# A change to a kernel

A Trainium2 kernel in raw Bass. Each change is traced through the code before it is run; then its result is given, and at the end why.

## The inputs

From the reference program:

~~~python
kernel_name = 'mk_gps_d1_gnn_r32_1caf4e'
~~~

The reference program's inputs, by name, type and shape:

~~~text
x: float32 [3125, 256]
src: int32 [50000]
dst: int32 [50000]
edge_attr_128: float32 [50000, 128]
L0_gnn_W_edge: float32 [128, 256]
L0_gnn_b_edge: float32 [256]
L0_gnn_W1: float32 [256, 256]
L0_gnn_b1: float32 [256]
L0_gnn_W2: float32 [256, 256]
L0_gnn_b2: float32 [256]
L0_gnn_eps: float32 []
L0_gnn_gamma: float32 [256]
L0_gnn_beta: float32 [256]
L0_mix_Wq: float32 [256, 256]
L0_mix_Wkv: float32 [512, 256]
L0_mix_Wproj: float32 [256, 256]
L0_mix_bproj: float32 [256]
L0_ffn_Wr: float32 [256, 8]
L0_ffn_br: float32 [8]
L0_ffn_ln_g: float32 [8, 256]
L0_ffn_ln_b: float32 [8, 256]
L0_ffn_W1: float32 [8, 256, 1024]
L0_ffn_b1: float32 [8, 1024]
L0_ffn_W2: float32 [8, 1024, 256]
L0_ffn_b2: float32 [8, 256]
~~~

## The kernel

This version passes the check below. Parts that the changes do not touch are left out, as marked.

~~~python
import concourse.bass as bass
from concourse import mybir
from contextlib import ExitStack
F32 = mybir.dt.float32
F32R = mybir.dt.float32r
I32 = mybir.dt.int32
ALU = mybir.AluOpType
ACT = mybir.ActivationFunctionType
AX = mybir.AxisListType
PE = mybir.EngineType.PE
DVE = mybir.EngineType.DVE
ACT_ENGINE = mybir.EngineType.Activation
POOL = mybir.EngineType.Pool
P = 128
NODES, DIM = 3125, 256
EDGES, EDGE_DIM = 50000, 128
EXPERTS, HIDDEN = 8, 1024
HEAD_DIM = 32
HALVES = DIM // P
TILE = 125
TILES = NODES // TILE
CHUNK_TILES = 5
CHUNKS = TILES // CHUNK_TILES
GT = 6
GROUP = GT * P
GROUPS = -(-EDGES // GROUP)
TAIL = EDGES - (GROUPS - 1) * GROUP
PAIRS = GT // 2
PIECES = 4
TAIL_ROWS = -(-TAIL // GT)
DEN0 = 2 * TILES + 1
NB = 2
WINDOW = P
WINDOWS = -(-NODES // WINDOW)
COLS = 448
COL_CHUNKS = -(-NODES // COLS)
NODES_PAD = COLS * COL_CHUNKS
H_COLS = NODES_PAD + WINDOW
SLOTS = (2 * NODES + EXPERTS * (P - 1)) // P
LIST = P // 2
MAIN = SLOTS - 4
# ... lines 42 to 48 stand in the diff
L2_STEPS = 10
# ... lines 50 to 56 stand in the diff
    def __call__(self, ins):
        self.n += 1
        ins.then_inc(self.sem, 1)
        self.eng.wait_ge(self.sem, self.base + self.n)
def build(nc, a, out):
    with ExitStack() as ctx:
        def sb(name, shape, dt=F32):
            return ctx.enter_context(nc.sbuf_tensor(name, shape, dt))
        def sem(name):
            return ctx.enter_context(nc.semaphore(name))
        node_table = nc.dram_tensor("node_table", [NODES, DIM], F32).ap()
        token_table = nc.dram_tensor("token_table", [NODES, DIM], F32).ap()
        split_table = nc.dram_tensor("split_table", [EXPERTS, P, 2 * W_COLS], F32).ap()
        def next_offset():
            return -(-nc.sbuf_base // 32) * 32
        hT_offset = next_offset()
        hT = sb("hT", [P, HALVES, H_COLS])
        qT = sb("qT", [P, HALVES, NODES_PAD])
        xs = sb("xs", [P, TILES, DIM])
        work_offset = next_offset()
        work = sb("work", [P, 9216])
        wts_offset = next_offset()
        wts = sb("wts", [P, 10752])
        stage_offset = next_offset()
        stage = sb("stage", [P, W_PIECE])
        def view(t, lo, *dims):
            n = 1
            for d in dims:
                n *= d
            v = t[:, lo:lo + n]
            if len(dims) == 2:
                v = v.rearrange("p (a b) -> p a b", b=dims[1])
            if len(dims) == 3:
                v = v.rearrange("p (a b c) -> p a b c", b=dims[1], c=dims[2])
            return v
        ea = view(work, 0, 2, GT, EDGE_DIM)
        xg_work = view(work, 1536, 2, GT, DIM)
        xg = [xg_work[:, 0], xg_work[:, 1]]
        msg = view(work, 4608, 2, GT, DIM)
        onehot = view(work, 7680, 2, GT, P)
        table_stage = view(work, 1536, 2, CHUNK_TILES, DIM)
        w_natural = view(work, 6144, 8, DIM)
        z1 = view(work, 0, 2, HALVES, COLS)
        y_cur = view(work, 0, 2, HALVES, CHUNK_TILES * TILE)
        xn_cur = view(work, 2560, 2, CHUNK_TILES, DIM)
        xnT = view(work, 5120, 4 * CHUNK_TILES, TILE).rearrange("p (u t h) c -> p u t h c", u=2, h=HALVES)
        ob = view(work, 6400, 2, 2 * CHUNK_TILES, P)
        oa = view(work, 0, 2, 2 * CHUNK_TILES, P)
        rt = view(work, 0, 6, TILES, EXPERTS)
        oh = work[:, 5120:5120 + 4 * CHUNK_TILES * LIST].rearrange("p (u s t c) -> p u s t c", u=2, s=2, t=CHUNK_TILES)
        tok = view(work, 0, TOKS, DIM)
        xeT = view(work, 1024, 2, HALVES, P)
        hid = view(work, 1536, 2, HIDDEN)
        ys = view(work, 3584, YS, DIM)
        raw = [wts[:, u * W_PIECE:(u + 1) * W_PIECE] for u in range(2)]
        raw_hi = [nc.alloc_sbuf_tensor_at(f"raw_hi{u}", [P, W_PIECE], F32R, offset=wts_offset + 4 * (2 + u) * W_PIECE)
                  for u in range(2)]
        raw_lo = [nc.alloc_sbuf_tensor_at(f"raw_lo{u}", [P, W_PIECE], F32R, offset=o)
                  for u, o in enumerate((wts_offset + 4 * 4 * W_PIECE, stage_offset))]
        bias = view(wts, 5376, 2, HIDDEN + DIM)
        wsplit = nc.alloc_sbuf_tensor_at("wsplit", [P, 2, 2 * W_COLS], F32R, offset=hT_offset)
        xeT_hi = nc.alloc_sbuf_tensor_at("xeT_hi", [P, 2, HALVES, P], F32R, offset=work_offset + 4 * 5120)
        xeT_lo = nc.alloc_sbuf_tensor_at("xeT_lo", [P, 2, HALVES, P], F32R, offset=work_offset + 4 * 5632)
        hidT_hi = nc.alloc_sbuf_tensor_at("hidT_hi", [P, HIDDEN // P, P], F32R, offset=work_offset + 4 * 6144)
        hidT_lo = nc.alloc_sbuf_tensor_at("hidT_lo", [P, HIDDEN // P, P], F32R, offset=work_offset + 4 * 7168)
        agg = view(wts, 5120, DIM)
        early = wts[:, 5376:]
        dst_i = early[0:GROUPS, 0:GROUP].bitcast(I32)
        dst_f = early[0:GROUPS, 768:768 + GROUP]
        rel = early[0:GROUPS, 1536:1536 + GROUP]
        src_i = early[0:GROUPS, 2304:2304 + GROUP].bitcast(I32)
        src_f = early[0:GROUPS, 3072:3072 + GROUP]
        qn = view(early, 2304, HALVES, COLS)
        dinv = view(early, 3200, 2, HALVES, COLS)
        relT = sb("relT", [P, GROUPS, GT])
        srcT = sb("srcT", [P, GROUPS, GT], I32)
        idx_cur = sb("idx_cur", [P, GT], I32)
        base_row = sb("base_row", [1, P], I32)
        miss_i = sb("miss_i", [1, 1], I32)
        gstat = sb("gstat", [GROUPS, 4])
        w_edge = sb("w_edge", [P, DIM])
        eaT = sb("eaT", [P, 2, GT, P])
        w1 = sb("w1", [P, HALVES, DIM])
        w2 = sb("w2", [P, HALVES, DIM])
        wqT = sb("wqT", [P, HALVES, DIM])
        wkvT = sb("wkvT", [P, HALVES, 2 * DIM])
        wpT = sb("wpT", [P, HALVES, DIM])
        wr = sb("wr", [P, HALVES, EXPERTS])
        br = sb("br", [P, EXPERTS])
        b_edge = sb("b_edge", [P, DIM])
# ... lines 147 to 173 left out
        bn = sb("bn", [P, HALVES, COL_CHUNKS, 6])
# ... lines 175 to 183 left out
        slot_f = sb("slot_f", [P, 3, LIST])
        tok_i = sb("tok_i", [P, LIST], I32)
        row_i = sb("row_i", [P, LIST], I32)
        ej = sb("ej", [P, 2, SLOTS])
        ej_i = sb("ej_i", [1, SLOTS + 8], I32)
        first_i = sb("first_i", [1, EXPERTS], I32)
        more_i = sb("more_i", [1, 1], I32)
        tokc = sb("tokc", [P, TOKS], I32)
# ... lines 192 to 197 left out
        x_in = [sem(f"x_in{c}") for c in range(CHUNKS)]
# ... lines 199 to 266 left out
        bn_var = sem("bn_var")
        bn_sd = sem("bn_sd")
        bn_ready = sem("bn_ready")
        y_relu = sem("y_relu")
        y_sum = sem("y_sum")
        y_T = sem("y_T")
        x1_ready = sem("x1_ready")
        x1_stats = sem("x1_stats")
        x1_stored = sem("x1_stored")
        l2_var = sem("l2_var")
        l2_sd = sem("l2_sd")
        l2_chain = sem("l2_chain")
        l2_ready = sem("l2_ready")
        tk_ready = sem("tk_ready")
        tk_stored = [sem(f"tk_stored{i}") for i in range(2)]
        tk_T = sem("tk_T")
        tk_xT = sem("tk_xT")
        tk_lg = sem("tk_lg")
        tk_scaled = sem("tk_scaled")
        lg_ready = sem("lg_ready")
        gate_in = sem("gate_in")
        gate_exp = sem("gate_exp")
        cnt_ready = sem("cnt_ready")
        rank_ps = sem("rank_ps")
        ob_ready = sem("ob_ready")
        oh_made = sem("oh_made")
        oa_ready = sem("oa_ready")
        list_step = sem("list_step")
        list_zero = sem("list_zero")
        tok_ready = sem("tok_ready")
        lists_ready = sem("lists_ready")
        raw_in = [sem(f"raw_in{u}") for u in range(2)]
        raw_high = sem("raw_high")
        raw_low = sem("raw_low")
        split_stored = [sem(f"split_stored{u}") for u in range(2)]
        w_in = [sem(f"w_in{u}") for u in range(2)]
        bias_in = [sem(f"bias_in{u}") for u in range(2)]
        xe_hi = sem("xe_hi")
        w_ready = sem("w_ready")
        cur_ready = sem("cur_ready")
        tok_in = [sem(f"tok_in{i}") for i in range(TOKS)]
        tok_T = sem("tok_T")
        xeT_half = sem("xeT_half")
        xeT_low = sem("xeT_low")
        hidT_low = sem("hidT_low")
        hidT_high = sem("hidT_high")
        hid_ps = sem("hid_ps")
        hid_b = sem("hid_b")
        hid_g = sem("hid_g")
        hidT_ps = sem("hidT_ps")
        y_ps = sem("y_ps")
        y_b = sem("y_b")
        y_w = sem("y_w")
        row_ready = sem("row_ready")
        acc_in = sem("acc_in")
        block = ctx.enter_context(nc.Block())
        def by_half(b):
            return b[:, 0:HALVES * P].rearrange("p (h c) -> p h c", h=HALVES)[:, :, 0:TILE]
        def experts_of(engine, j, n):
            return nc.values_load_multi_w_load_instructions(ej_i[0:1, bass.ds(j + 3, n)], engines=(engine,), min_val=0,
                                                            max_val=EXPERTS - 1)[1]
        def node_rows(dram, sbuf, c):
            d = dram[bass.ds(c * CHUNK_TILES * TILE, CHUNK_TILES * TILE), :].rearrange("(t p) d -> p t d", p=TILE)
            return [(d[0:DMA_ROWS], sbuf[0:DMA_ROWS]), (d[DMA_ROWS:TILE], sbuf[DMA_ROWS:TILE])]
        def load_edges(sp, g, n, u, fresh):
            if not fresh:
                sp.wait_ge(eaT_ps, n - 1)
            rows = a["edge_attr_128"][bass.ds(g * GROUP, GROUP), :].rearrange("(p j) d -> p (j d)", j=GT)
            sp.dma_start(ea[:, u].rearrange("p j d -> p (j d)"), rows).then_inc(ea_in[u], 16)
        def load_tail(sp, n, u, passes):
# ... lines 337 to 342 left out
            rows = a["edge_attr_128"][start:start + full * GT, :].rearrange("(p j) d -> p (j d)", j=GT)
            sp.dma_start(ea[0:full, u].rearrange("p j d -> p (j d)"), rows).then_inc(ea_in[u], 16)
# ... lines 345 to 377 left out
        def copy_window(act, n):
            act.wait_ge(agg_ready, n + 1)
            act.wait_ge(agg_T, n)
            nc.scalar.copy(agg, bank[5][:, 0:DIM]).then_inc(agg_copied, 1)
        def copy_edges(act, n, u, fresh, alone=0):
# ... lines 383 to 385 left out
            nc.scalar.copy(eaT[:, u].rearrange("p (b k) c -> p b (k c)", b=2), eaT_out).then_inc(eaT_ready, 1)
        def relu_messages(act, n, u):
            for q in range(PAIRS):
                act.wait_ge(sums_done, PAIRS * n + q + 1)
                nc.scalar.activation(msg[:, u, 2 * q:2 * q + 2], msg[:, u, 2 * q:2 * q + 2], ACT.Relu
                                     ).then_inc(msg_ready, 1)
        def mark_window(dve, g, u):
            nc.vector.tensor_tensor(onehot[:, u], iota_f[:].unsqueeze(1).to_broadcast([P, GT, P]),
                                    relT[:, bass.ds(g, 1)].rearrange("p a j -> p (a j)").unsqueeze(2).to_broadcast([P, GT, P]),
                                    ALU.is_equal).then_inc(onehot_ready, 1)
        def add_nodes(dve, n, r, b, u):
            for q in range(PAIRS):
                dve.wait_ge(e_ready, PAIRS * n + q + 1)
                dve.wait_ge(xg_in[b][q], 32 * (r + 1))
                nc.vector.tensor_tensor(msg[:, u, 2 * q:2 * q + 2],
                                        bank[2 + q][:].rearrange("p (k c) -> p k c", k=2),
                                        xg[b][:, 2 * q:2 * q + 2], ALU.add).then_inc(sums_done, 1)
        def add_window(dve, n, start, mixed, fresh=False):
            dve.wait_ge(agg_T, n + 1)
            if not fresh:
                dve.wait_ge(agg_read, n)
            dve.wait_ge(mx_h, mixed)
            w = hT[:, :, bass.ds(start, WINDOW)]
            nc.vector.tensor_tensor(w, bank[5][:, DIM:2 * DIM].rearrange("p (h c) -> p h c", h=HALVES),
                                    w, ALU.add).then_inc(agg_read, 1)
        def mixed_by(n):
            return min(TILES, n // 2 + 1)
        def rounds_of(b):
# ... lines 414 to 423 stand in the diff
                sp.wait_ge(raw_low, i - 1)
            d, s = raw_piece(i)
            sp.dma_start(s, d).then_inc(raw_in[i % 2], 16)
        def store_split(sp, i):
            e, lo = i // W_PIECES, i % W_PIECES * W_PIECE
            sp.wait_ge(raw_low, i + 1)
            sp.dma_start(split_table[e, :, lo:lo + W_PIECE], raw_hi[i % 2][:].bitcast(F32)).then_inc(split_stored[i % 2], 16)
            sp.dma_start(split_table[e, :, W_COLS + lo:W_COLS + lo + W_PIECE], raw_lo[i % 2][:].bitcast(F32)).then_inc(split_stored[i % 2], 16)
        def round_high(act, i):
            act.wait_ge(raw_in[i % 2], 16 * (i // 2 + 1))
            if i >= 2:
                act.wait_ge(split_stored[i % 2], 32 * (i // 2))
            nc.scalar.copy(raw_hi[i % 2][:], raw[i % 2]).then_inc(raw_high, 1)
        def round_low(dve, i):
            dve.wait_ge(raw_high, i + 1)
            if i >= 2:
                dve.wait_ge(split_stored[i % 2], 32 * (i // 2))
            nc.vector.tensor_tensor(raw_lo[i % 2][:], raw[i % 2], raw_hi[i % 2][:].bitcast(F32), ALU.subtract
                                    ).then_inc(raw_low, 1)
        def load_weights(sp, e):
            sp.dma_start(wsplit[:, e % 2].bitcast(F32), split_table[e]).then_inc(w_in[e % 2], 16)
        def load_biases(sp, e):
            sp.dma_start(bias[:, e % 2, 0:HIDDEN], a["L0_ffn_b1"][e].partition_broadcast(P)).then_inc(bias_in[e % 2], 16)
            sp.dma_start(bias[:, e % 2, HIDDEN:HIDDEN + DIM], a["L0_ffn_b2"][e].partition_broadcast(P)).then_inc(bias_in[e % 2], 16)
        @block.sync
        def _(sp):
            def load_x(c):
                for d, s in node_rows(a["x"], xs[:, c * CHUNK_TILES:(c + 1) * CHUNK_TILES], c):
                    sp.dma_start(s, d).then_inc(x_in[c], 16)
            load_x(0)
            sp.wait_ge(ids_memset, 2)
            for name, t in (("dst", dst_i), ("src", src_i)):
                v = a[name]
                full = (GROUPS - 1) * GROUP
                sp.dma_start(t[0:GROUPS - 1], v[0:full].rearrange("(g e) -> g e", e=GROUP)).then_inc(ids_in, 16)
                sp.dma_start(t[GROUPS - 1:GROUPS, 0:TAIL], v[full:EDGES].unsqueeze(0)).then_inc(ids_in, 16)
            for c in range(1, CHUNKS):
                load_x(c)
            load_edges(sp, 0, 0, 0, True)
            load_edges(sp, 1, 1, 1, True)
            loads = [
                (eps1[:], a["L0_gnn_eps"].partition_broadcast(P)),
                (wr[:], a["L0_ffn_Wr"].rearrange("(k p) e -> p k e", p=P)),
                (br[:], a["L0_ffn_br"].partition_broadcast(P)),
            ]
            for n, name in enumerate(("L0_gnn_b1", "L0_gnn_b2", "L0_gnn_gamma", "L0_gnn_beta", "L0_mix_bproj")):
                loads.append((cvec[:, n], a[name].rearrange("(h p) -> p h", p=P)))
            for t, name in ((ln_g, "L0_ffn_ln_g"), (ln_b, "L0_ffn_ln_b")):
                for h in range(HALVES):
                    loads.append((t[:, :, h], a[name][:, h * P:(h + 1) * P].rearrange("e p -> p e")))
            assert len(loads) + 6 == CONST_DMAS
            with nc.allow_non_contiguous_dma(reason="small columns of constants"):
                for s, d in loads:
                    sp.dma_start(s, d).then_inc(consts_in, 16)
            for c in range(CHUNKS):
                sp.wait_ge(rows_ready, c + 1)
# ... lines 480 to 497 stand in the diff
            with sp.If(again > 0):
                with sp.Fori(0, WINDOWS) as w:
                    n0 = (w + 1) * GROUPS
                    with sp.Fori(0, GROUPS - 1) as g:
                        load_edges(sp, g, n0 + g + 1, 0, False)
                    load_tail(sp, n0 + GROUPS, 0, w + 1)
            with sp.Else():
                sp.nop()
            sp.wait_ge(edges_done, 1)
            load_biases(sp, 0)
            sp.wait_ge(ao_ps, 2 * COL_CHUNKS)
            load_biases(sp, 1)
            def store_rows(c, u):
                sp.wait_ge(x1_ready, 3 * c + 3)
                for d, s in node_rows(out, xs[:, bass.ds(c * CHUNK_TILES, CHUNK_TILES)], c):
                    sp.dma_start(d, s).then_inc(x1_stored, 16)
                sp.wait_ge(tk_ready, c + 1)
                for d, s in node_rows(token_table, xn_cur[:, u], c):
                    sp.dma_start(d, s).then_inc(tk_stored[u], 16)
            for c in range(CHUNKS):
                store_rows(c, c % 2)
            for u in range(2):
                sp.wait_ge(split_stored[u], 16 * SPLITS)
            sp.wait_ge(y_sum, CHUNKS)
            def weights_there(e):
                sp.wait_ge(bias_in[e % 2], 32 * (e // 2 + 1))
                sp.wait_ge(w_in[e % 2], 16 * (e // 2 + 1))
                sp.sem_inc(w_ready, 1)
            for e in range(EXPERTS):
                if e == 1:
                    sp.wait_ge(x1_stats, CHUNKS)
                    sp.wait_ge(tk_ready, CHUNKS)
                    sp.wait_ge(x1_stored, 32 * CHUNKS)
                if e == 2:
                    sp.wait_ge(lists_ready, 1)
                if e >= 2:
                    done = sp.value_load(first_i[0:1, e - 1:e], min_val=1, max_val=SLOTS)
                    sp.wait_ge(y_b, done)
                    load_biases(sp, e)
                load_weights(sp, e)
                if e == 1:
                    weights_there(0)
                if e >= 1:
                    weights_there(e)
            sp.wait_ge(acc_in, 16 * MAIN)
            second = sp.value_load(more_i[0:1, 0:1], min_val=0, max_val=1)
            with sp.If(second > 0):
                sp.wait_ge(acc_in, 16 * SLOTS)
            with sp.Else():
                sp.nop()
        @block.gpsimd
        def _(pool):
            step = Chain(pool, pool_chain)
            nc.gpsimd.iota(iota_i[:], pattern=[[1, P]], base=0, channel_multiplier=0).then_inc(consts_made, 1)
            nc.gpsimd.iota(part_i[:], pattern=[[1, 1]], base=0, channel_multiplier=1).then_inc(consts_made, 1)
# ... lines 553 to 570 left out
            for c in range(CHUNKS - 1):
# ... lines 572 to 577 left out
            for c in range(2):
                pool.wait_ge(rows_stored[c], 32 * ((CHUNKS + 1 - c) // 2))
            pool.wait_ge(tables_ready, 3)
            for n in range(GROUPS):
                rows = P if n < GROUPS - 1 else TAIL_ROWS
                if n >= NB:
                    pool.wait_ge(sums_done, PAIRS * (n - NB + 1))
                for j in range(GT):
                    pool.indirect_dma_start(out=xg[n % NB][0:rows, j], out_offset=None, in_=node_table,
                                            in_offset=bass.IndirectOffsetOnAxis(ap=srcT[0:rows, n, j:j + 1], axis=0)
# ... lines 588 to 610 left out
            for c in range(CHUNKS):
                add_attention(c, c % 2)
            def weigh_slots(c, u, fresh):
# ... lines 614 to 616 left out
                for s in range(2):
                    o = oa[0:TILE, u, s * CHUNK_TILES:(s + 1) * CHUNK_TILES]
                    pool.wait_ge(oh_made, 2 * c + s + 1)
                    for k, v in enumerate((tokid[0:TILE, ts_], rs[0:TILE, (4, 5)[s], ts_])):
                        nc.gpsimd.tensor_tensor(o[:, :, k * LIST:(k + 1) * LIST], oh[0:TILE, u, s],
                                                v.unsqueeze(2).to_broadcast([TILE, CHUNK_TILES, LIST]), ALU.mult
                                                ).then_inc(oa_ready, 1)
            for c in range(CHUNKS):
                weigh_slots(c, c % 2, c < 2)
            for u in range(2):
                pool.wait_ge(tk_stored[u], 32 * ((CHUNKS + 1 - u) // 2))
            pool.wait_ge(x1_stored, 32 * CHUNKS)
            pool.wait_ge(tok_ready, 1)
            def fetch(j, r, u, fresh):
# ... lines 631 to 633 left out
                if not fresh:
                    pool.wait_ge(tok_T, j - TOKS + 1)
# ... lines 636 to 649 left out
            for k in range(TOKS):
                fetch(k, 0, k, True)
            pool.wait_ge(lists_ready, 1)
            for k in range(TOKS):
                fetch(TOKS + k, 1, k, False)
                put(k, k % 2, k, k == 0)
            with pool.Fori(1, MAIN // TOKS - 1) as i:
                for k in range(TOKS):
                    fetch(TOKS * (i + 1) + k, i + 1, k, False)
                    put(TOKS * i + k, k % 2, k)
            for k in range(TOKS):
                put(MAIN - TOKS + k, k % 2, k)
            second = pool.value_load(more_i[0:1, 0:1], min_val=0, max_val=1)
            with pool.If(second > 0):
                for k in range(TOKS):
                    fetch(MAIN + k, MAIN // TOKS, k, False)
                for k in range(TOKS):
                    put(MAIN + k, k % 2, k)
# ... lines 668 to 670 left out
        def _(pe):
# ... lines 672 to 749 left out
            def attn_out(c):
                pe.wait_ge(qn_ready, c + 1)
                pe.wait_ge(den_out, 2 * min(c + 2, COL_CHUNKS))
# ... lines 753 to 760 left out
            for n in range(GROUPS):
# ... lines 762 to 778 left out
                if n >= DEN0 and (n - DEN0) % 2 == 0 and (n - DEN0) // 2 < COL_CHUNKS:
# ... lines 780 to 784 left out
            attn_out(COL_CHUNKS - 1)
# ... lines 786 to 823 left out
            with pe.Fori(0, (COL_CHUNKS - 3) // 2) as i:
# ... lines 825 to 828 left out
            mlp1(COL_CHUNKS - 1, 0, False)
            mlp2(COL_CHUNKS - 2, 1, False)
            mlp2(COL_CHUNKS - 1, 0, False)
# ... lines 832 to 858 left out
            for c in range(CHUNKS):
# ... lines 860 to 863 left out
                if c + 3 < CHUNKS:
                    y_transpose(c + 3, (c + 3) % 2, False)
                if c + 1 < CHUNKS:
# ... lines 867 to 875 left out
            nc.tensor.matmul(bank[1][:, 0:2 * LIST], zeros[:, 0:P], zeros[:, 0:2 * LIST], start=True, stop=False,
                             skip_group_check=True)
            def collect(c, u):
                pe.wait_ge(ob_ready, 2 * c + 2)
                pe.wait_ge(oa_ready, 4 * c + 4)
                for t in range(2 * CHUNK_TILES):
                    last = nc.tensor.matmul(bank[1][:, 0:2 * LIST], ob[0:TILE, u, t], oa[0:TILE, u, t],
                                            start=False, stop=True, skip_group_check=True)
                last.then_inc(list_step, 1)
            for c in range(CHUNKS):
# ... lines 886 to 894 left out
            def slot_up(j, u, e, fresh):
# ... lines 896 to 898 left out
                for c in range(2):
# ... lines 900 to 902 left out
                    for k in range(HALVES):
                        for m, (x, lo) in enumerate(((xeT_hi, 0), (xeT_hi, W_COLS), (xeT_lo, 0))):
                            w = w_set[:, lo + k * HIDDEN + c * 512:lo + k * HIDDEN + (c + 1) * 512]
# ... lines 906 to 917 left out
            def slot_down(j, e, fresh):
# ... lines 919 to 922 left out
                for k in range(HIDDEN // P):
                    if k % 4 == 0:
                        pe.wait_ge(hidT_low, 2 * j + k // 4 + 1)
                    for m, (x, lo) in enumerate(((hidT_hi, 0), (hidT_hi, W_COLS), (hidT_lo, 0))):
                        lo += HALVES * HIDDEN + k * DIM
                        last = nc.tensor.matmul(bank[5][:, 0:DIM], x[:, k], w_set[:, lo:lo + DIM], start=(k == 0 and m == 0),
                                                stop=(k == HIDDEN // P - 1 and m == 2))
# ... lines 930 to 935 left out
            def slots(j0, n):
                fresh = j0 == 0
                e0, e1 = experts_of(PE, j0, 2)
                slot_transpose(j0, 0, j0 // TOKS, fresh)
                slot_up(j0, 0, e0, fresh)
                slot_transpose(j0 + 1, 1, j0 // TOKS, False)
                slot_step(j0, 0, 2, j0 // TOKS, e0, e1, fresh)
                if n > 4:
                    with pe.Fori(0, (n - 4) // 4) as i:
                        e = experts_of(PE, j0 + 4 * i + 1, 5)
                        for k in range(4):
                            slot_step(j0 + 4 * i + 1 + k, (k + 1) % 2, (k + 3) % TOKS, j0 // TOKS + i + (k + 3) // TOKS,
# ... lines 948 to 950 left out
                slot_step(j, 1, TOKS - 1, (j0 + n) // TOKS - 1, e0, e1)
# ... lines 952 to 956 left out
            slots(0, MAIN)
            second = pe.value_load(more_i[0:1, 0:1], min_val=0, max_val=1)
            with pe.If(second > 0):
                slots(MAIN, SLOTS - MAIN)
# ... lines 961 to 963 left out
        def _(act):
# ... lines 965 to 976 left out
            for c in range(CHUNKS):
# ... lines 978 to 985 left out
            nc.scalar.copy(wqT[:], bank[0][:].rearrange("p (k c) -> p k c", k=2)).then_inc(wT_copied, 1)
            for k in range(2):
                nc.scalar.copy(wkvT[:, k], bank[1 + k][:]).then_inc(wT_copied, 1)
            nc.scalar.copy(wpT[:], bank[3][:].rearrange("p (k c) -> p k c", k=2)).then_inc(wT_copied, 1)
            act.wait_ge(xn_ready, TILES)
            nc.scalar.preload_act_table(ACT.Exp)
            def mix_xT(t):
                if t >= 2:
                    act.wait_ge(mx_q, t - 1)
                nc.scalar.copy(xT_t[:, t % 2, :, 0:TILE], xT_out).then_inc(mx_xT, 1)
            def mix_kv(t):
# ... lines 997 to 1002 left out
                nc.scalar.copy(v_t[0:TILE, :, 0:P], bank[6][0:TILE, DIM:2 * DIM].rearrange("p (h c) -> p h c", h=HALVES)
# ... lines 1004 to 1010 left out
            def copy_context():
                act.wait_ge(ctxT_ps, 1)
                nc.scalar.copy(ctxT[:], bank[6][:, 0:HALVES * P].rearrange("p (h c) -> p h c", h=HALVES)
                               ).then_inc(ctxT_ready, 1)
            def copy_attn_w():
                act.wait_ge(aw_ps, 1)
                nc.scalar.copy(attn_w[:], bank[7][:].rearrange("p (h c) -> p h c", h=2)).then_inc(aw_ready, 1)
# ... lines 1018 to 1021 left out
                for h in range(HALVES):
                    nc.scalar.activation(dinv[:, c % 2, h], bank[6 + h][:, 0:COLS],
                                         ACT.Identity, bias=tiny[:]).then_inc(den_out, 1)
            def attn_bias(c):
                for o in range(HALVES):
                    act.wait_ge(ao_ps, 2 * c + o + 1)
                    nc.scalar.activation(qT[:, o, c * COLS:(c + 1) * COLS], bank[6 + o][:, 0:COLS], ACT.Identity,
                                         bias=cvec[:, BPROJ, o:o + 1]).then_inc(ao_ready, 1)
            def copy_group(n):
                copy_edges(act, n, n % 2, n < 2)
                if n % 2 == 0 and n < 2 * TILES:
                    mix_xT(n // 2)
            copy_group(0)
            for n in range(GROUPS):
                if n + 1 < GROUPS:
                    copy_group(n + 1)
                if 1 <= n <= 2 * TILES:
                    if n % 2 == 1:
                        mix_kv(n // 2)
                    else:
                        mix_q(n // 2 - 1)
                if n == 2 * TILES:
                    copy_context()
                if n == DEN0:
                    copy_attn_w()
                if n > DEN0 and (n - DEN0 - 1) % 2 == 0 and (n - DEN0 - 1) // 2 < COL_CHUNKS:
                    attn_den((n - DEN0 - 1) // 2)
                if n >= DEN0 + 4 and (n - DEN0 - 4) % 2 == 0:
                    attn_bias((n - DEN0 - 4) // 2)
# ... lines 1051 to 1058 stand in the diff
            with act.If(again > 0):
                with act.Fori(0, WINDOWS) as w:
                    with act.Fori(0, GROUPS) as g:
                        n = (w + 1) * GROUPS + g
                        copy_edges(act, n, 0, False, 1)
                        relu_messages(act, n, 0)
                        copy_window(act, n)
            with act.Else():
                act.nop()
            def mlp1(c, u, fresh):
                for o in range(HALVES):
                    act.wait_ge(z1_ps, 2 * c + o + 1)
                    if not fresh:
                        act.wait_ge(z2_ps, 2 * (c - 1))
                    nc.scalar.activation(z1[:, u, o], bank[o][:, 0:COLS], ACT.Relu, bias=cvec[:, B1, o:o + 1]
                                         ).then_inc(z1_ready, 1)
            def mlp2(c, u):
                for o in range(HALVES):
                    act.wait_ge(z2_ps, 2 * c + o + 1)
                    nc.scalar.activation(hT[:, o, bass.ds(c * COLS, COLS)], bank[2 + o][:, 0:COLS], ACT.Identity,
                                         bias=cvec[:, B2, o:o + 1]).then_inc(z2_ready, 1)
            mlp1(0, 0, True)
            mlp1(1, 1, True)
            mlp2(0, 0)
            with act.Fori(0, (COL_CHUNKS - 3) // 2) as i:
                mlp1(2 * i + 2, 0, False)
                mlp2(2 * i + 1, 1)
                mlp1(2 * i + 3, 1, False)
                mlp2(2 * i + 2, 0)
            mlp1(COL_CHUNKS - 1, 0, False)
            mlp2(COL_CHUNKS - 2, 1)
            mlp2(COL_CHUNKS - 1, 0)
# ... lines 1091 to 1113 left out
            def copy_rows(c, u, fresh):
# ... lines 1115 to 1118 left out
                for b, m in enumerate((4, 4, 2)):
                    nc.scalar.copy(flat[:, 4 * b:4 * b + m], bank[4 + b][:, 0:m * TILE].rearrange("p (m c) -> p m c", m=m)
# ... lines 1121 to 1123 left out
            for c in range(CHUNKS):
                if c + 2 < CHUNKS:
# ... lines 1126 to 1129 left out
            copy_rows(CHUNKS - 1, (CHUNKS - 1) % 2, False)
# ... lines 1131 to 1133 left out
            act.wait_ge(tk_ready, CHUNKS)
# ... lines 1135 to 1140 left out
            def slot_copy(j, fresh):
                for c in range(2):
# ... lines 1143 to 1145 left out
                    nc.scalar.copy(hidT_hi[:, 4 * c:4 * c + 4], bank[3 + c][:].rearrange("p (k c) -> p k c", k=4)
                                   ).then_inc(hidT_high, 1)
            def slot_high(j, u, fresh):
# ... lines 1149 to 1151 left out
                nc.scalar.copy(xeT_hi[:, u], xeT[:, u]).then_inc(xe_hi, 1)
# ... lines 1153 to 1160 left out
            def slots(j0, n):
# ... lines 1162 to 1166 left out
                if n > 4:
                    with act.Fori(0, (n - 4) // 4) as i:
                        for k in range(4):
                            slot_step(j0 + 4 * i + 1 + k, (k + 1) % 2, (k + 1) % YS)
# ... lines 1171 to 1177 left out
            slots(0, MAIN)
            second = act.value_load(more_i[0:1, 0:1], min_val=0, max_val=1)
            with act.If(second > 0):
                slots(MAIN, SLOTS - MAIN)
# ... lines 1182 to 1184 left out
        def _(dve):
            step = Chain(dve, dve_chain)
            def moments_to_ln(chain, t, n):
                s = st[0:TILE, bass.ds(t, n)].rearrange("p t s -> p s t")
                L = ln[0:TILE, :, bass.ds(t, n)]
                chain(nc.vector.tensor_tensor(L[:, 0], s[:, 1], s[:, 4], ALU.subtract))
# ... lines 1191 to 1215 left out
            step(nc.vector.tensor_scalar(rel, dst_f, gstat[:, 0:1], None, ALU.subtract))
# ... lines 1217 to 1235 left out
            for c in range(2, CHUNKS):
# ... lines 1237 to 1240 left out
            dve.wait_ge(rows_ready, CHUNKS - 1)
# ... lines 1242 to 1275 left out
                n = COLS // 2
                d = dinv[:, c % 2, k // 2, k % 2 * n:(k % 2 + 1) * n]
                dve.wait_ge(den_out, 2 * c + 2)
                nc.vector.reciprocal(d, d).then_inc(den_inv, 1)
            def attn_norm(c):
                dve.wait_ge(den_inv, PIECES * (c + 1))
                if c >= 1:
                    dve.wait_ge(ao_ps, 2 * c)
                nc.vector.scalar_tensor_tensor(out=qn, in0=dinv[:, c % 2], scalar=1e6,
                                               in1=qT[:, :, c * COLS:(c + 1) * COLS],
                                               op0=ALU.min, op1=ALU.mult).then_inc(qn_ready, 1)
            def windows_from(g):
                return nc.values_load_multi_w_load_instructions(base_row[0:1, g:g + GT], engines=(DVE,), min_val=0,
                                                                max_val=NODES - 1)[1]
            dve.wait_ge(h_zero, 1)
            h_group(0)
            for n in range(GROUPS):
                if n + 1 < GROUPS:
                    h_group(n + 1)
                if n >= 2:
                    add_window(dve, n - 2, starts[(n - 2) % GT], mixed_by(n + 1), n == 2)
                if n >= 2:
                    dve.wait_ge(agg_ready, n - 1)
                mark_window(dve, n, n % 2)
                if n % 2 == 1 and n < 2 * TILES:
                    mix_k(n // 2)
                c, late = (n - DEN0 - 1) // 2, (n - DEN0 - 1) % 2
                if 0 <= c < COL_CHUNKS:
                    attn_inverse(c, 2 * late)
# ... lines 1305 to 1312 stand in the diff
                    mask_context()
                if 0 <= c < COL_CHUNKS:
                    attn_inverse(c, 2 * late + 1)
                    if late:
# ... lines 1317 to 1322 stand in the diff
                dve.wait_ge(pass_tables, 1)
                nc.vector.scalar_tensor_tensor(out=rel, in0=dst_f, scalar=float(4 * FAR), in1=rel,
                                               op0=ALU.add, op1=ALU.mult).then_inc(pass_tables, 1)
                dve.wait_ge(pass_tables, 2)
                nc.vector.tensor_scalar(rel, rel, float(4 * FAR), None, ALU.subtract).then_inc(pass_tables, 1)
                dve.wait_ge(pass_tables, 3)
                dve.wait_ge(pass_T, 1)
                nc.vector.tensor_copy(relT[:], bank[4][:, 0:GT * GROUPS].rearrange("p (j g) -> p g j", j=GT)
                                      ).then_inc(pass_done, 1)
                with dve.Fori(0, WINDOWS) as w:
                    dve.wait_ge(pass_done, w + 1)
                    dve.sem_inc(pass_begun, 1)
                    with dve.Fori(0, GROUPS) as g:
                        n = (w + 1) * GROUPS + g
                        mark_window(dve, g, 0)
                        add_nodes(dve, n, n - GROUPS + rounds_of(0), 0, 0)
                        add_window(dve, n, w * WINDOW, TILES)
                    nc.vector.tensor_scalar(relT[:], relT[:], float(WINDOW), None, ALU.subtract).then_inc(pass_done, 1)
                dve.wait_ge(agg_read, (WINDOWS + 1) * GROUPS)
            with dve.Else():
                dve.nop()
            dve.wait_ge(agg_read, GROUPS)
            nc.vector.memset(eq[:], 0.0).then_inc(edges_done, 1)
            for c in range(COL_CHUNKS):
                dve.wait_ge(z2_ready, 2 * c + 2)
                for o in range(HALVES):
                    last = nc.vector.bn_stats(bn[:, o, c], hT[:, o, c * COLS:min((c + 1) * COLS, NODES)])
            step(last)
# ... lines 1351 to 1358 left out
            nc.vector.tensor_tensor(bns[:, 3], cvec[:, BETA], bns[:, 0], ALU.subtract).then_inc(bn_ready, 1)
            dve.wait_ge(x_again, 32 * CHUNKS)
            def residual(c):
                dve.wait_ge(y_T, c + 1)
                for b, m in enumerate((2, 2, 1)):
                    rows = xs[0:TILE, bass.ds(c * CHUNK_TILES + 2 * b, m)]
                    nc.vector.tensor_tensor(rows, bank[b][0:TILE, 0:m * DIM].rearrange("p (m d) -> p m d", m=m), rows,
# ... lines 1366 to 1373 left out
            def norm_of_rows(c):
# ... lines 1375 to 1379 left out
                chain(nc.vector.scalar_tensor_tensor(out=L[3], in0=L[2], scalar=LN_EPS, in1=L[3],
                                                     op0=ALU.subtract, op1=ALU.mult))
# ... lines 1382 to 1387 left out
                assert chain.n == L2_STEPS
# ... lines 1389 to 1394 left out
            for c in range(CHUNKS):
# ... lines 1396 to 1399 left out
            for c in range(CHUNKS - 3, CHUNKS - 1):
# ... lines 1401 to 1405 left out
            scale_logits(CHUNKS - 1)
            dve.wait_ge(tk_scaled, CHUNKS)
# ... lines 1408 to 1422 left out
            nc.vector.tensor_tensor(S[:, 2], S[:, 1], S[:, 0], ALU.subtract).then_inc(gate_in, 1)
# ... lines 1424 to 1440 left out
            step(nc.vector.tensor_tensor(X[:, 5], X[:, 4], X[:, 3], ALU.subtract))
            step(nc.vector.tensor_scalar(X[:, 2], X[:, 5], float(P), None, ALU.mult))
            step(nc.vector.tensor_tensor(R[:, 5], R[:, 5], total, ALU.subtract))
# ... lines 1444 to 1453 left out
            def mark_slots(c, u, fresh):
# ... lines 1455 to 1458 left out
                for s in range(2):
                    narrow = [TILE, CHUNK_TILES, LIST]
                    nc.vector.tensor_tensor(oh[0:TILE, u, s], iota_f[0:TILE, 0:LIST].unsqueeze(1).to_broadcast(narrow),
# ... lines 1462 to 1469 left out
            for c in range(CHUNKS):
                mark_slots(c, c % 2, c < 2)
            for e in range(1, EXPERTS):
                step(nc.vector.scalar_tensor_tensor(out=ej[0:1, 0], in0=iota_f[0:1, 0:SLOTS], scalar=ex[0:1, 5, e:e + 1],
                                                    in1=ej[0:1, 0], op0=ALU.is_ge, op1=ALU.add))
            step(nc.vector.tensor_copy(ej_i[:, 3:3 + SLOTS], ej[0:1, 0]))
            step(nc.vector.tensor_copy(first_i[:], ex[0:1, 5]))
            step(nc.vector.tensor_scalar(more_i[:], ex[0:1, 4, EXPERTS - 1:EXPERTS], float(MAIN), None, ALU.is_gt))
            dve.wait_ge(list_step, CHUNKS)
            step(nc.vector.tensor_copy(slot_f[:, 0:2], bank[1][:, 0:2 * LIST].rearrange("p (a s) -> p a s", a=2)))
            step(nc.vector.tensor_scalar(slot_f[:, 2], slot_f[:, 0], 1.0, 0.0, ALU.subtract, ALU.max))
# ... lines 1481 to 1500 left out
            def slot_copy(j, fresh):
                for c in range(2):
# ... lines 1503 to 1505 left out
                    nc.vector.tensor_tensor(hidT_lo[:, 4 * c:4 * c + 4], bank[3 + c][:].rearrange("p (k c) -> p k c", k=4),
                                            hidT_hi[:, 4 * c:4 * c + 4].bitcast(F32), ALU.subtract).then_inc(hidT_low, 1)
            def slot_low(j, u, fresh):
# ... lines 1509 to 1511 left out
                nc.vector.tensor_tensor(xeT_lo[:, u], xeT[:, u], xeT_hi[:, u].bitcast(F32), ALU.subtract).then_inc(xeT_low, 1)
            def slot_out(j, e):
                dve.wait_ge(y_ps, j + 1)
                if j >= YS:
                    dve.wait_ge(row_ready, j - YS + 2)
                b2 = bias[:, bass.ds(e % 2, 1), HIDDEN:HIDDEN + DIM].rearrange("p a c -> p (a c)")
                nc.vector.tensor_tensor(ys[:, j % YS], bank[5][:, 0:DIM], b2, ALU.add).then_inc(y_b, 1)
# ... lines 1519 to 1539 left out
            slots(0, MAIN)
            second = dve.value_load(more_i[0:1, 0:1], min_val=0, max_val=1)
            with dve.If(second > 0):
                slots(MAIN, SLOTS - MAIN)
            with dve.Else():
                dve.nop()
_INS = ['x', 'src', 'dst', 'edge_attr_128', 'L0_gnn_W_edge', 'L0_gnn_b_edge', 'L0_gnn_W1', 'L0_gnn_b1', 'L0_gnn_W2',
        'L0_gnn_b2', 'L0_gnn_eps', 'L0_gnn_gamma', 'L0_gnn_beta', 'L0_mix_Wq', 'L0_mix_Wkv', 'L0_mix_Wproj',
        'L0_mix_bproj', 'L0_ffn_Wr', 'L0_ffn_br', 'L0_ffn_ln_g', 'L0_ffn_ln_b', 'L0_ffn_W1', 'L0_ffn_b1', 'L0_ffn_W2',
# ... lines 1549 to 1564 left out
~~~

## The check

Each version is built for the chip and then run in the instruction-level simulator with its race detector on. The run must end, and the outputs must be finite and agree with the reference within bounds. A version can fail by a data race, a semaphore race, a deadlock, NaN or inf, wrong values, a read of memory that it has not written, or a refusal by the build. The simulator fills memory that was never written with NaN and refuses most reads of bytes that still belong to an earlier tile.

## Change 1, to the kernel above

~~~diff
--- before.py
+++ after.py
@@ -42,7 +42,7 @@
 TOKS = 4
 YS = 4
 W_COLS = HALVES * HIDDEN + HIDDEN // P * DIM
-W_PIECE = 1024
+W_PIECE = 512
 W_PIECES = W_COLS // W_PIECE
 SPLITS = EXPERTS * W_PIECES
 CONST_DMAS = 18
@@ -50,7 +50,7 @@
 FAR = 8192
 LN_EPS = 1e-5
 DMA_ROWS = 112
-assert GROUPS % 2 == 0 and SLOTS <= LIST and YS == TOKS and MAIN % TOKS == 0 and MAIN % 2 == 0 and CHUNKS % 2 == 1 and 2 * (TILES + COL_CHUNKS) + 2 == GROUPS
+assert GROUPS % 2 == 0 and SLOTS <= LIST and YS == TOKS and MAIN % TOKS == 0 and MAIN % 2 == 0 and CHUNKS % 2 == 1 and 2 * (TILES + COL_CHUNKS) + 2 == GROUPS == SPLITS + 2
 class Chain:
     def __init__(self, eng, sem, base=0):
         self.eng, self.sem, self.base, self.n = eng, sem, base, 0
@@ -414,10 +414,12 @@
             return len(range(b, GROUPS, NB))
         def raw_piece(i):
             e, q = i // W_PIECES, i % W_PIECES
-            if q < HALVES:
-                return a["L0_ffn_W1"][e][q * P:(q + 1) * P, :], raw[i % 2]
+            first = HALVES * HIDDEN // W_PIECE
+            if q < first:
+                k, c = q * W_PIECE // HIDDEN, q * W_PIECE % HIDDEN
+                return a["L0_ffn_W1"][e][k * P:(k + 1) * P, c:c + W_PIECE], raw[i % 2]
             rows = W_PIECE // DIM * P
-            return (a["L0_ffn_W2"][e][(q - HALVES) * rows:(q - HALVES + 1) * rows, :].rearrange("(c p) d -> p c d", p=P),
+            return (a["L0_ffn_W2"][e][(q - first) * rows:(q - first + 1) * rows, :].rearrange("(c p) d -> p c d", p=P),
                     raw[i % 2].rearrange("p (c d) -> p c d", d=DIM))
         def load_raw(sp, i):
             if i >= 2:
@@ -480,18 +482,21 @@
                 for d, s in node_rows(node_table, table_stage[:, c % 2], c):
                     sp.dma_start(d, s).then_inc(rows_stored[c % 2], 16)
             load_raw(sp, 0)
+            load_raw(sp, 1)
             for n in range(2, GROUPS - 1):
                 load_edges(sp, n, n, n % 2, False)
-                if n % 2 == 1 and (n - 1) // 2 < SPLITS:
-                    load_raw(sp, (n - 1) // 2)
-                if n % 2 == 0 and n >= 6:
-                    store_split(sp, (n - 6) // 2)
+                if n >= 5:
+                    load_raw(sp, n - 3)
+                if n >= 7:
+                    store_split(sp, n - 7)
                 c = n - 2 * TILES - 1
                 if 0 <= c < CHUNKS:
                     for d, s in node_rows(a["x"], xs[:, c * CHUNK_TILES:(c + 1) * CHUNK_TILES], c):
                         sp.dma_start(s, d).then_inc(x_again, 16)
             load_tail(sp, GROUPS - 1, 1, 0)
-            for i in range((GROUPS - 2 - 6) // 2 + 1, SPLITS):
+            for i in range(GROUPS - 1 - 7, SPLITS):
+                if i + 4 < SPLITS:
+                    load_raw(sp, i + 4)
                 store_split(sp, i)
             sp.wait_ge(tables_ready, 3)
             again = sp.value_load(miss_i[0:1, 0:1], min_val=0, max_val=1)
@@ -1051,8 +1056,8 @@
                 if n >= 1:
                     copy_window(act, n - 1)
                 relu_messages(act, n, n % 2)
-                if n % 2 == 0 and n >= 2:
-                    round_high(act, (n - 2) // 2)
+                if n >= 2:
+                    round_high(act, n - 2)
             copy_window(act, GROUPS - 1)
             attn_bias(COL_CHUNKS - 1)
             again = act.value_load(miss_i[0:1, 0:1], min_val=0, max_val=1)
@@ -1305,8 +1310,8 @@
                 add_nodes(dve, n, n // NB, n % NB, n % 2)
                 if n >= 1 and (n - 1) % GT == 0:
                     starts = windows_from(n - 1)
-                if n % 2 == 1 and n >= 3:
-                    round_low(dve, (n - 3) // 2)
+                if n >= 3:
+                    round_low(dve, n - 3)
                 if n % 2 == 0 and 2 <= n <= 2 * TILES:
                     mix_q(n // 2 - 1)
                 if n == 2 * TILES:
@@ -1317,6 +1322,7 @@
                         attn_norm(c)
             for n in range(GROUPS - 2, GROUPS):
                 add_window(dve, n, starts[n % GT], TILES)
+            round_low(dve, SPLITS - 1)
             again = dve.value_load(miss_i[0:1, 0:1], min_val=0, max_val=1)
             with dve.If(again > 0):
                 nc.vector.tensor_scalar(rel, rel, float(WINDOW), None, ALU.is_ge).then_inc(pass_tables, 1)
~~~

### Trace

1. The hunks in order.
- Constants: `W_PIECE` goes from 1024 to 512. This resizes `stage`, `raw`, `raw_hi`, `raw_lo`, `W_PIECES` and `SPLITS`.
- Assert: it gains `GROUPS == SPLITS + 2`.
- `raw_piece`: new source slices of `L0_ffn_W1` and `L0_ffn_W2`.
- Sync queue: `load_raw(sp, 1)` moves ahead of the loop. `load_raw(n - 3)` runs for n >= 5 and `store_split(n - 7)` for n >= 7. The tail loop covers 58..63 and holds late loads.
- Scalar queue: `round_high(n - 2)` runs for every n >= 2.
- Vector queue: `round_low(n - 3)` runs for every n >= 3, plus `round_low(SPLITS - 1)` after the loop.
- Semaphores touched: `raw_in`, `raw_high`, `raw_low`, `split_stored`.

2. Constants. GROUPS = ceil(50000/768) = 66, TILES = 25, COL_CHUNKS = 7. W_COLS = 2048 + 8*256 = 4096, so W_PIECES = 8 and SPLITS = 64. The assert reads 2*32 + 2 = 66 = 64 + 2, which holds.

3. Layout in `wts`, in fp32 columns.
- `raw` takes 0..1024 and `raw_hi` takes 1024..2048.
- `raw_lo[0]` starts at 4*512 = 2048 and ends at 2560.
- `raw_lo[1]` fills the 512-column `stage`.
- `agg` begins at 5120 and `early` at 5376, so none of these overlap.
- The early `load_raw(1)` writes 512..1024, which the old `load_raw(0)` wrote at the same place in the queue. SBUF use only shrinks.

4. Does `raw_piece` still match the table columns? `first` = 2048/512 = 4.
- q = 0..3 gives k = 0,0,1,1 and c = 0,512,0,512, so k*1024 + c = q*512 = `lo`.
- For q = 4..7, `rows` = 2*128 = 256, covering W2 rows 0..1024. The view `p c d` is 2*256 = 512 columns wide.
- Its place is 2048 + (q-4)*512 = q*512, which agrees with the `HALVES * HIDDEN + k * DIM` read in `slot_down`.

The values and shapes are right.

5. Coverage of indices.
- Loads: 0 and 1 ahead of the loop, then n = 5..64 gives 2..61, and the tail loop gives 62 and 63.
- Stores: n = 7..64 gives 0..57, and the tail loop gives 58..63.
- `round_high`: n = 2..65 gives 0..63.
- `round_low`: n = 3..65 gives 0..62, then 63.

Every piece appears once on each queue. Each `split_stored[u]` ends at 32 stores * 32 = 1024 = `16 * SPLITS`, the final wait.

6. Can two loads share one `raw_in[u]` in flight? `load_raw(i)` runs `sp.wait_ge(raw_low, i - 1)`, so piece i-2 has been rounded. `round_low(i-2)` itself followed `raw_high`, which followed `raw_in`. One load per semaphore is in flight, and no semaphore race shows there.

7. First trips, to see whether the waits can be met in queue order.
- SP n = 5: `load_edges(5)`, then `load_raw(2)` waits `raw_low >= 1`. That is `round_low(0)` in Vector trip 3. It needs `raw_high >= 1` from Scalar trip 2, fed by the load of piece 0. Met.
- SP n = 6: `load_edges(6)`, then `load_raw(3)` waits `raw_low >= 2`, which is `round_low(1)` in Vector trip 4. It needs `raw_high >= 2` from Scalar trip 3. For i < 2 there is no `split_stored` wait. Met.

8. SP n = 7, the first trip with a store. In code order the queue has `load_edges(7)`, `load_raw(4)`, `store_split(0)`. `load_raw(4)` executes `sp.wait_ge(raw_low, 3)`, so three rounds must be done: pieces 0, 1 and 2. What does `round_low(2)` need?
- It runs `dve.wait_ge(raw_high, 3)` and then `dve.wait_ge(split_stored[0], 32 * (2 // 2))`, which is 32.
- `round_high(2)` runs `act.wait_ge(split_stored[0], 32)` as well, before its copy.
- The only increments of `split_stored[0]` before piece 2 come from the two DMAs of `store_split(0)`.
- That call stands after `load_raw(4)` on the same sync queue, whose wait blocks what follows it.

9. Could the store be issued from elsewhere, or could `raw_low` reach 3 another way? `store_split` is called only in this loop and in the tail loop, both on SP. `raw_low` is incremented only in `round_low`, whose calls are all on Vector in ascending order. At this point it holds 2.

The cycle is SP `raw_low >= 3`, then Vector `round_low(2)` and Scalar `round_high(2)` on `split_stored[0] >= 32`, then `store_split(0)` behind SP's wait. It closes on every schedule.

10. How did the old order avoid this? `store_split(0)` ran at n = 6, and `load_raw(4)` only at n = 9. Store i-4 was therefore already queued when load i waited on `raw_low >= i-1`. The new pairing puts load n-3 = i directly before store n-7 = i-4.

11. Remaining places. The tail loop has the same order: at i = 58, `load_raw(62)` waits `raw_low >= 61`, so `round_low(60)` waits for store 58, which comes next on SP. It would stop there too. The engines that stop first are Scalar in trip 4, at `round_high(2)`, and Vector in trip 5, at `round_low(2)`. PE and GpSimd then starve on `msg_ready` and `sums_done`. The left-out lines of the PE loop cannot release SP, since they neither issue the store nor appear in `round_low`.

12. Is anything met earlier? Pieces 0 and 1 use disjoint buffers. `raw_hi[0]` and `raw_lo[0]` are not rewritten before the stop, because both rewrites wait for the store. The operands keep their dtypes and memories and the tensors shrink, so no build refusal shows. The forecast is a hang at SP trip n = 7, certain on every schedule: `load_raw(4)` waits for a round that waits for the store queued just behind it.

Verdict before the run: it deadlocks (chance of passing: 2 in 100).

### Result

The version deadlocked.

~~~text
DeadlockException: Deadlock detected!
simulate(): machine quiescent with 6 timeline(s) still parked — deadlock:
  Core 0: SP waits for DVE, DVE waits for ACT, ACT waits for SP.
  The program has branches, so an instruction said to be still to come may never run.
  Core 0: SP is stuck at I-124 (DMACopy, kernel.py:428): raw_low (Sem215) is 2 and must be >= 3. DVE I-10764 (TensorTensor, kernel.py:443) would add 1, but comes 15 instructions after I-10738, where DVE is stuck; 61 more instructions would add to it.
  Core 0: DVE is stuck at I-10738 (EventSemaphore, just before kernel.py:1257): mx_xT (Sem150) is 3 and must be >= 4. ACT I-8657 (TensorCopy, kernel.py:1000) would add 1, but comes 3 instructions after I-8652, where ACT is stuck; 21 more instructions would add to it.
  Core 0: ACT is stuck at I-8652 (TensorCopy, kernel.py:438): split_stored0 (Sem216) is 0 and must be >= 32. SP I-126 (DMACopy, kernel.py:432) would add 16, but comes 1 instruction after I-124, where SP is stuck; 63 more instructions would add to it.
  Core 0: PE is stuck at I-2801 (EventSemaphore, just before kernel.py:370): agg_read (Sem147) is 3 and must be >= 4. DVE I-10743 (TensorTensor, kernel.py:409) would add 1, but comes 4 instructions after I-10738, where DVE is stuck; 63 more instructions would add to it.
  Core 0: PL is stuck at I-959 (RegisterMove, just before kernel.py:591): sums_done (Sem143) is 15 and must be >= 18. DVE I-10755 (TensorTensor, kernel.py:400) would add 1, but comes 9 instructions after I-10738, where DVE is stuck; 185 more instructions would add to it.
~~~

## Trying a fix

Steps 8 and 9 found this cycle. SP's `raw_low` of 2 against 3 is `load_raw(4)`; ACT's `split_stored0` of 0 against 32 is `round_high(2)`; `store_split(0)` is SP's I-126. DVE's `mx_xT` stop only follows ACT's. Step 11's tail has the same slip, so both places are mended.

~~~diff
--- before.py
+++ after.py
@@ -486,8 +486,8 @@
             for n in range(2, GROUPS - 1):
                 load_edges(sp, n, n, n % 2, False)
+                if n >= 7:
+                    store_split(sp, n - 7)
                 if n >= 5:
                     load_raw(sp, n - 3)
-                if n >= 7:
-                    store_split(sp, n - 7)
                 c = n - 2 * TILES - 1
                 if 0 <= c < CHUNKS:
@@ -496,7 +496,7 @@
             load_tail(sp, GROUPS - 1, 1, 0)
             for i in range(GROUPS - 1 - 7, SPLITS):
+                store_split(sp, i)
                 if i + 4 < SPLITS:
                     load_raw(sp, i + 4)
-                store_split(sp, i)
             sp.wait_ge(tables_ready, 3)
             again = sp.value_load(miss_i[0:1, 0:1], min_val=0, max_val=1)
~~~

Store i-4 needs only `raw_low >= i - 3`, and now precedes load i, whose wait needs round i-2 and hence that store. At trip n, SP waits for Vector trip n-2, as in the passing version. Buffer guards and semaphore totals stay as traced. The remaining risk is a left-out PE or `stage` dependence hidden by the hang; edge loads already ran as far as group 7, which makes that unlikely. Chance of passing: 92 in 100.

The patched version passed the check.

The run confirms that both swaps together pass, though not on a chip; the tail swap was not tested alone. This cures the fault. It gives up nothing: store n-7 waits for `raw_low` n-6, below the n-4 that the load needs anyway.

The forecast's "as in the passing version" is true of odd trips; in even trips SP waited only for Vector trip n-3 before the change. No other printed place needs mending.

## Why change 1 failed

The deciding rule is in the code: a queue runs in order, so a store that a round needs has to be queued before the load that waits for that round. With two buffers, load i waits for `round_low(i - 2)`, which needs piece i-4 stored. Before the change that store stood three trips ahead.

A chip would hang too: the Trainium skill's page "Debugging Trainium Hangs" lists unsatisfiable semaphore waits as a cause.

The trace in hindsight. The forecast was right. Steps 8 and 9 decided it and hold.

Step 11 is false in two places. "Vector in trip 5, at `round_low(2)`": DVE stopped 15 instructions before that subtract, on `mx_xT` 3 against 4, likely in `h_group(6)`, whose lines are left out. "PE and GpSimd then starve on `msg_ready` and `sums_done`": PE waits on `agg_read`, 3 against 4; only the Pool half holds, 15 against 18.

Step 9's cycle survives, since DVE still depends on ACT and ACT on SP. Step 11's tail-loop hang was never reached; the patched version passed with that loop's order swapped as well.

To carry over. When loads and stores of a buffer ring share one in-order queue and the ring's rotation is retimed, check for each load that the stores needed by the rounds it waits on are already ahead of it in that queue.
